# A change to a kernel

A Trainium2 kernel in Tile for eight cores. Each change is traced through the code before it is run; then its result is given, and at the end why.

## The inputs

From the reference program:

~~~python
kernel_name = 'mk_seq_preln_d1_jaxref_r4_3eaa76'
~~~

The reference program's inputs, by name, type and shape, before any split over the cores:

~~~text
L0_attn_x: bfloat16 [8, 1024, 256]
L0_attn_Win0: bfloat16 [768, 256]
L0_attn_bin0: bfloat16 [768]
L0_attn_Wout0: bfloat16 [256, 256]
L0_attn_bout0: bfloat16 [256]
L0_attn_Win1: bfloat16 [768, 256]
L0_attn_bin1: bfloat16 [768]
L0_attn_Wout1: bfloat16 [256, 256]
L0_attn_bout1: bfloat16 [256]
L0_attn_Win2: bfloat16 [768, 256]
L0_attn_bin2: bfloat16 [768]
L0_attn_Wout2: bfloat16 [256, 256]
L0_attn_bout2: bfloat16 [256]
L0_ffn_routing_W: bfloat16 [8, 256]
L0_ffn_expert_bias: bfloat16 [8]
L0_ffn_sW1: bfloat16 [256, 128]
L0_ffn_sb1: bfloat16 [128]
L0_ffn_sW2: bfloat16 [128, 256]
L0_ffn_sb2: bfloat16 [256]
L0_ffn_rW1: bfloat16 [8, 256, 128]
L0_ffn_rb1: bfloat16 [8, 128]
L0_ffn_rW2: bfloat16 [8, 128, 256]
L0_ffn_rb2: bfloat16 [8, 256]
~~~

## The kernel

This version passes the check below.

~~~python
import concourse.bass as bass
import concourse.tile as tile
from concourse import mybir
from concourse.masks import make_identity
DT = mybir.dt
BF, F16, F32, FR = DT.bfloat16, DT.float16, DT.float32, DT.float32r
A = mybir.AluOpType
AF = mybir.ActivationFunctionType
AX = mybir.AxisListType
SCALE = 1.0 / (32.0 ** 0.5)
EPS = 1e-5
def input_shard_spec():
    return {"L0_attn_x": (("core_a", "core_b", "hbm"), None, None)}
class Level:
    pass
def kernel(tc, ins, outs):
    nc = tc.nc
    x = ins["L0_attn_x"]
    out = outs[0]
    every = nc.dram_tensor("every_rows", [8, 8, 128, 256], BF)
    from contextlib import ExitStack
    es = ExitStack()
    with es:
        cst = es.enter_context(tc.tile_pool(name="cst", bufs=1))
        wrk = es.enter_context(tc.tile_pool(name="wrk", bufs=2))
        ldes = ExitStack()
        pmm = es.enter_context(tc.tile_pool(name="pmm", bufs=2, space=bass.MemoryType.PSUM))
        pS = es.enter_context(tc.tile_pool(name="pS", bufs=2, space=bass.MemoryType.PSUM))
        pA = es.enter_context(tc.tile_pool(name="pA", bufs=1, space=bass.MemoryType.PSUM))
        ld = ldes.enter_context(tc.tile_pool(name="ld", bufs=1))
        def mmt(shape, dt=F32):
            return pmm.tile(shape, dt, tag="mm", name="mm")
        nc.scalar.preload_act_table_set("natural_log_exp_and_others")
        xt = cst.tile([128, 8, 256], BF, name="xt")
        xr = x[0].rearrange("(t p) d -> p t d", p=128)
        nc.sync.dma_start(out=xt[:, 0:4], in_=xr[:, 0:4])
        wn = []
        for l in range(3):
            w = ld.tile([128, 6, 256], BF, name=f"wn{l}")
            (nc.scalar if l == 0 else nc.sync).dma_start(
                out=w[:], in_=ins[f"L0_attn_Win{l}"][:, :].rearrange("(n p) m -> p n m", p=128))
            wo = ld.tile([128, 2, 256], BF, name=f"won{l}")
            nc.sync.dma_start(
                out=wo[:], in_=ins[f"L0_attn_Wout{l}"][:, :].rearrange("(n p) m -> p n m", p=128))
            wn.append((w, wo))
        brow = ld.tile([33, 128], BF, name="brow")
        for l in range(3):
            nc.sync.dma_start(out=brow[6 * l:6 * l + 6], in_=ins[f"L0_attn_bin{l}"][:].rearrange("(r c) -> r c", c=128))
            nc.sync.dma_start(out=brow[18 + 2 * l:20 + 2 * l], in_=ins[f"L0_attn_bout{l}"][:].rearrange("(r c) -> r c", c=128))
        nc.sync.dma_start(out=brow[24:25], in_=ins["L0_ffn_sb1"][:].rearrange("(r c) -> r c", c=128))
        nc.sync.dma_start(out=brow[25:33], in_=ins["L0_ffn_rb1"][:, :])
        bo2row = cst.tile([1, 256], BF, name="bo2row")
        nc.sync.dma_start(out=bo2row[:], in_=ins["L0_attn_bout2"][:].rearrange("(r c) -> r c", r=1))
        nc.sync.dma_start(out=xt[:, 4:8], in_=xr[:, 4:8])
        w1 = cst.tile([128, 9, 2, 128], BF, name="w1")
        nc.sync.dma_start(out=w1[:, 0], in_=ins["L0_ffn_sW1"][:, :].rearrange("(m p) h -> p m h", p=128))
        nc.sync.dma_start(out=w1[:, 1:9], in_=ins["L0_ffn_rW1"][:, :, :].rearrange("e (m p) h -> p e m h", p=128))
        w2 = cst.tile([128, 9, 256], BF, name="w2")
        nc.sync.dma_start(out=w2[:, 0], in_=ins["L0_ffn_sW2"][:, :])
        nc.sync.dma_start(out=w2[:, 1:9], in_=ins["L0_ffn_rW2"][:, :, :].rearrange("e h d -> h e d"))
        b2 = cst.tile([9, 256], BF, name="b2")
        nc.sync.dma_start(out=b2[0:8], in_=ins["L0_ffn_rb2"][:, :])
        nc.sync.dma_start(out=b2[8:9], in_=ins["L0_ffn_sb2"][:].rearrange("(r c) -> r c", r=1))
        rwn = ld.tile([8, 256], BF, name="rwn")
        nc.sync.dma_start(out=rwn[:], in_=ins["L0_ffn_routing_W"][:, :])
        ebb = cst.tile([128, 8], BF, name="ebb")
        nc.sync.dma_start(out=ebb[:], in_=ins["L0_ffn_expert_bias"][:].rearrange("(r c) -> r c", r=1).broadcast_to([128, 8]))
        idf = cst.tile([128, 128], F32, name="idf")
        make_identity(nc, idf[:])
        idb = cst.tile([128, 128], BF, name="idb")
        nc.vector.tensor_copy(idb[:], idf[:])
        ones_b = cst.tile([128, 128], BF, name="ones_b")
        nc.vector.memset(ones_b[:], 1.0)
        ones_f = cst.tile([128, 32], F32, name="ones_f")
        nc.vector.memset(ones_f[:], 1.0)
        ones_h = cst.tile([128, 32], F16, name="ones_h")
        nc.vector.memset(ones_h[:], 1.0)
        epst = cst.tile([128, 1], F32, name="epst")
        nc.vector.memset(epst[:], EPS)
        half = cst.tile([128, 8], F32, name="half")
        nc.vector.memset(half[:], 0.5)
        sel = cst.tile([8, 8, 128], BF, name="sel")
        nc.vector.tensor_copy(sel[:], idb[0:8, 0:8].unsqueeze(2).broadcast_to([8, 8, 128]))
        shp = []
        for g in range(2):
            s = cst.tile([128, 4, 4, 32], BF, name=f"shp{g}")
            nc.vector.memset(s[:], 0.0)
            shp.append(s)
        xTh = cst.tile([128, 2, 512], FR, tag="curh1", name="xTh")
        xTl = cst.tile([128, 2, 512], FR, tag="curl1", name="xTl")
        mv = cst.tile([128, 4, 2], F32, name="mv")
        for t in range(4):
            st = wrk.tile([128, 6], F32, name="st")
            nc.vector.bn_stats(st[:], xt[:, t])
            nc.vector.bn_aggr(mv[:, t], st[:])
        rstd = cst.tile([128, 4], F32, name="rstd")
        mh = cst.tile([128, 4], F32, name="mh")
        nc.vector.memset(mh[:], -0.5)
        ve = cst.tile([128, 4], F32, name="ve")
        nc.vector.tensor_scalar(ve[:], mv[:, :, 1], EPS, None, A.add)
        nc.gpsimd.tensor_tensor(rstd[:], ve[:], mh[:], A.pow)
        xn = ld.tile([128, 4, 256], F32, name="xn")
        for t in range(4):
            nc.vector.tensor_scalar(xn[:, t], xt[:, t], mv[:, t, 0:1], rstd[:, t:t + 1], A.subtract, A.mult)
        for m in range(2):
            ps = mmt([128, 512])
            for t in range(4):
                nc.tensor.transpose(ps[:, 128 * t:128 * t + 128], xn[:, t, 128 * m:128 * m + 128], idf[:])
            nc.scalar.copy(xTh[:, m], ps[:])
            nc.vector.tensor_tensor(xTl[:, m], ps[:], xTh[:, m].bitcast(F32), A.subtract)
        bT = cst.tile([128, 33], F32, name="bT")
        wT, woT, bo = [None] * 3, [None] * 3, [None] * 2
        psb = mmt([128, 64], BF)
        nc.tensor.transpose(psb[:, 0:33], brow[:], idb[0:33, 0:33])
        nc.vector.tensor_copy(bT[:], psb[:, 0:33])
        def prep_win(l):
            w, _ = wn[l]
            t_ = (ld if l == 0 else cst).tile([128, 2, 768], FR, name=f"wT{l}")
            wT[l] = t_
            def half(m):
                ps = mmt([128, 1024], BF)
                for n in range(6):
                    nc.tensor.transpose(ps[:, 128 * n:128 * n + 128], w[:, n, 128 * m:128 * m + 128], idb[:])
                (nc.vector.tensor_copy if m else nc.scalar.copy)(t_[:, m], ps[:, 0:768])
            return [lambda m=m: half(m) for m in range(2)]
        def prep_wout(l):
            _, wo = wn[l]
            to = cst.tile([128, 2, 256], FR, name=f"woT{l}")
            woT[l] = to
            def go():
                ps = mmt([128, 1024], BF)
                for m in range(2):
                    for n in range(2):
                        nc.tensor.transpose(ps[:, 256 * m + 128 * n:256 * m + 128 * n + 128],
                                            wo[:, n, 128 * m:128 * m + 128], idb[:])
                nc.vector.tensor_copy(to[:], ps[:, 0:512])
            def bias():
                bv = cst.tile([128, 2, 2], FR, name=f"bv{l}")
                nc.vector.tensor_copy(bv[:], bT[:, 6 * l + 4:6 * l + 6].unsqueeze(2).broadcast_to([128, 2, 2]))
                b_ = cst.tile([128, 2], F32, name=f"boe{l}")
                ps = mmt([128, 2, 2])
                for n in range(2):
                    for m in range(2):
                        nc.tensor.matmul(ps[:, n], lhsT=to[:, m, 128 * n:128 * n + 128], rhs=bv[:, m], start=m == 0, stop=m == 1)
                nc.vector.tensor_tensor(b_[:], ps[:, :, 0], bT[:, 18 + 2 * l:20 + 2 * l], A.add)
                bo[l] = b_
            def bias2():
                bv2 = ld.tile([128, 2, 128], FR, name="bv2")
                nc.vector.tensor_copy(bv2[:], bT[:, 16:18].unsqueeze(2).broadcast_to([128, 2, 128]))
                ps = mmt([128, 256])
                for m in range(2):
                    nc.tensor.matmul(ps[:], lhsT=bv2[:, m], rhs=to[:, m], start=m == 0, stop=False)
                nc.tensor.matmul(ps[:], lhsT=ones_b[0:1, :], rhs=bo2row[:], start=False, stop=True)
                nc.vector.tensor_copy(bo2[:], ps[:])
                psr = mmt([128, 64], BF)
                for m in range(2):
                    nc.tensor.transpose(psr[:, 8 * m:8 * m + 8], rwn[:, 128 * m:128 * m + 128], idb[0:8, 0:8])
                nc.vector.tensor_copy(rwT[:], psr[:, 0:16])
            return [go, bias if l < 2 else bias2]
        bo2 = cst.tile([128, 256], F32, name="bo2")
        rwT = cst.tile([128, 2, 8], BF, name="rwT")
        def split(hi, lo, ps, bias=None):
            if bias is None:
                nc.scalar.copy(hi, ps)
                nc.vector.tensor_tensor(lo, ps, hi.bitcast(F32), A.subtract)
            else:
                nc.scalar.activation(hi, ps, AF.Identity, bias=bias)
                nc.vector.scalar_tensor_tensor(lo, ps, bias, hi.bitcast(F32), A.add, A.subtract)
        geo = [
            dict(C=128, S=64, rows=512, blocks=[(0, 512)], vbase=[64 * c for c in range(7)], sb=[(0, 4), (4, 7)]),
            dict(C=256, S=192, rows=832, blocks=[(0, 512), (512, 320)],
                 vbase=[192 * c + 128 * t for c in range(4) for t in range(2)], sb=[(0, 2), (2, 4)]),
            dict(C=512, S=448, rows=960, blocks=[(0, 512), (512, 448)],
                 vbase=[448 * c + 128 * t for c in range(2) for t in range(4)], sb=[(0, 1), (1, 2)]),
        ]
        L = []
        for l in range(3):
            R = geo[l]["rows"]
            QK = F32 if l == 0 else FR
            nv = len(geo[l]["vbase"])
            d = dict(geo[l])
            d["qh"] = cst.tile([128, 2, R], QK, tag=f"qh{l % 2}", name="qh")
            d["kh"] = cst.tile([128, 2, R], QK, tag=f"kh{l % 2}", name="kh")
            if l:
                d["ql"] = cst.tile([128, 2, R], FR, tag=f"ql{l % 2}", name="ql")
                d["kl"] = cst.tile([128, 2, R], FR, tag=f"kl{l % 2}", name="kl")
            d["V"] = cst.tile([128, nv, 256], F32 if l == 0 else BF, tag=f"V{l % 2}", name="V")
            if l == 1:
                d["Vl"] = cst.tile([128, nv, 256], BF, tag="Vl", name="Vl")
            d["cur"] = (xTh, xTl) if l == 0 else tuple(
                cst.tile([128, 2, 1024], FR, tag=f"cur{x_}{l - 1}", name="cur") for x_ in "hl")
            L.append(d)
        def qkv_items(l, bi):
            d = L[l]
            b0, bn = d["blocks"][bi]
            curs = d["cur"]
            def qk(n):
                ps = mmt([128, 512])
                i = 0
                for cur in curs:
                    for m in range(2):
                        nc.tensor.matmul(ps[:, 0:bn], lhsT=wT[l][:, m, 128 * n:128 * n + 128],
                                         rhs=cur[:, m, b0:b0 + bn], start=i == 0, stop=i == 3)
                        i += 1
                g = n % 2
                bias = bT[:, 6 * l + n:6 * l + n + 1] if n < 2 else None
                nm = "q" if n < 2 else "k"
                hi = d[nm + "h"][:, g, b0:b0 + bn]
                if l == 0:
                    if bias is not None:
                        nc.vector.tensor_scalar(hi, ps[:, 0:bn], bias, None, A.add)
                    else:
                        nc.scalar.copy(hi, ps[:, 0:bn])
                else:
                    split(hi, d[nm + "l"][:, g, b0:b0 + bn], ps[:, 0:bn], bias)
            def vv(vis):
                ps = mmt([128, 2, 256])
                for x_, vi in enumerate(vis):
                    vb = d["vbase"][vi]
                    i = 0
                    for cur in curs:
                        for m in range(2):
                            nc.tensor.matmul(ps[:, x_], lhsT=cur[:, m, vb:vb + 128], rhs=wT[l][:, m, 512:768],
                                             start=i == 0, stop=i == 3)
                            i += 1
                nn = len(vis)
                vs = d["V"][:, vis[0]:vis[0] + nn]
                nc.scalar.copy(vs, ps[:, 0:nn])
                if l == 1:
                    nc.vector.tensor_tensor(d["Vl"][:, vis[0]:vis[0] + nn], ps[:, 0:nn], vs, A.subtract)
            vl = [vi for vi, vb in enumerate(d["vbase"]) if (vb + 128 <= b0 + bn) and (bi == 0 or vb + 128 > b0)]
            its = [lambda n=n: qk(n) for n in (0, 2, 1, 3)]
            for i in range(0, len(vl), 2):
                its.append(lambda v=vl[i:i + 2]: vv(v))
            return its
        units = [(l, s, g) for l in range(3) for s in range(2) for g in range(2)]
        US = {}
        def ugeo(u):
            l, s, g = u
            d = L[l]
            c0, c1 = d["sb"][s]
            chs = list(range(c0, c1))
            return l, s, g, d, chs, d["C"], d["S"], len(chs) * d["C"], d["C"] // 128
        def p1_items(u):
            l, s, g, d, chs, C, S, W, nkt = ugeo(u)
            st = US[u] = {}
            qh, kh = d["qh"], d["kh"]
            c0 = chs[0]
            if l == 0:
                us = [[(c - c0, 128 * (c - c0), S * c, S * c) for c in chs]]
            elif l == 1:
                us = [[(2 * (c - c0) + t, 256 * t, S * c + 128 * t, S * c) for t in range(2)] for c in chs]
            else:
                us = [[(t, 0, S * c0 + 128 * t, S * c0)] for t in range(4)]
            def go(un, p):
                if "mx" not in st:
                    st["mx"] = wrk.tile([128, 4, 4], F32, name="mx")
                tiles = [mmt([128, 512]) for _ in range(2)]
                for ui, (qt, col, q0, k0) in enumerate(un):
                    for hh in range(2):
                        r = slice(64 * p + 32 * hh, 64 * p + 32 * hh + 32)
                        nc.tensor.matmul(tiles[hh][:, col:col + C], lhsT=qh[r, g, q0:q0 + 128],
                                         rhs=kh[r, g, k0:k0 + C], start=ui == 0, stop=ui == len(un) - 1)
                q0 = un[0][0]
                for hh in range(2):
                    nc.vector.tensor_reduce(
                        st["mx"][:, q0:q0 + len(un), 2 * p + hh],
                        tiles[hh][:, 0:len(un) * C].rearrange("q (t k) -> q t k", k=C),
                        axis=AX.X, op=A.max, negate=True)
            return [lambda un=un, p=p: go(un, p) for un in us for p in range(2)]
        def shift(u):
            l, s, g, d, chs, C, S, W, nkt = ugeo(u)
            st = US[u]
            nqt = W // 128
            sh, mx = shp[g], st["mx"]
            nc.vector.tensor_copy(sh[:, 0:nqt, :, 0], mx[:, 0:nqt])
            nc.vector.tensor_tensor(sh[:, 0:nqt, :, 1], mx[:, 0:nqt], sh[:, 0:nqt, :, 0], A.subtract)
            pt = mmt([128, 512], BF)
            for t in range(nqt):
                nc.tensor.transpose(pt[:, 128 * t:128 * t + 128], sh[:, t].rearrange("p h r -> p (h r)"), idb[:])
            shT = st["shT"] = wrk.tile([128, 512], BF, name="shT")
            nc.vector.tensor_copy(shT[:, 0:W], pt[:, 0:W])
        def p2(u, kt, p):
            l, s, g, d, chs, C, S, W, nkt = ugeo(u)
            st = US[u]
            if p == 0:
                st["P", kt] = wrk.tile([128, 4, 512], [F32, F16, BF][l], tag="P", name="P")
            P = st["P", kt]
            ps = pS.tile([128, 2, 512], F32, tag="S", name="S2")
            terms = [(d["kh"], d["qh"])] if l == 0 else [(d["kh"], d["qh"]), (d["kh"], d["ql"]), (d["kl"], d["qh"])]
            for ti, (ka, qa) in enumerate(terms):
                for ci, c in enumerate(chs):
                    for hh in range(2):
                        r = slice(64 * p + 32 * hh, 64 * p + 32 * hh + 32)
                        nc.tensor.matmul(ps[:, hh, C * ci:C * ci + C],
                                         lhsT=ka[r, g, S * c + 128 * kt:S * c + 128 * kt + 128],
                                         rhs=qa[r, g, S * c:S * c + C],
                                         start=ti == 0 and ci == 0, stop=False)
            for hh in range(2):
                r = slice(64 * p + 32 * hh, 64 * p + 32 * hh + 32)
                nc.tensor.matmul(ps[:, hh, 0:W], lhsT=ones_b[r, :], rhs=st["shT"][r, 0:W], start=False, stop=True)
            nc.scalar.activation(P[:, 2 * p:2 * p + 2, 0:W], ps[:, :, 0:W], AF.Exp, scale=SCALE)
        def pv(u, kt):
            l, s, g, d, chs, C, S, W, nkt = ugeo(u)
            st = US[u]
            if kt == 0:
                st["aO"] = pA.tile([128, 512], F32, tag="aO", name="aO")
                st["aS"] = pA.tile([128, 512], F32, tag="aS", name="aS")
            aO, aS, P = st["aO"], st["aS"], st["P", kt]
            ones = [ones_f, ones_h, ones_b][l]
            for j in range(4):
                nc.tensor.matmul(aS[32 * j:32 * j + 32, 0:W], lhsT=ones[:, 0:32], rhs=P[:, j, 0:W],
                                 start=kt == 0, stop=kt == nkt - 1, tile_position=(0, 32 * j))
            vs = [d["V"], d["Vl"]] if l == 1 else [d["V"]]
            for vi_, Vx in enumerate(vs):
                for ci, c in enumerate(chs):
                    for j in range(4):
                        nc.tensor.matmul(aO[32 * j:32 * j + 32, C * ci:C * ci + C],
                                         lhsT=Vx[:, (c * nkt + kt), 128 * g + 32 * j:128 * g + 32 * j + 32],
                                         rhs=P[:, j, C * ci:C * ci + C],
                                         start=kt == 0 and vi_ == 0 and ci == 0,
                                         stop=kt == nkt - 1 and vi_ == len(vs) - 1 and ci == len(chs) - 1,
                                         tile_position=(0, 32 * j))
            if kt == nkt - 1:
                rinv = wrk.tile([128, 512], F32, name="rinv", bufs=1)
                nc.scalar.activation(rinv[:, 0:W], aS[:, 0:W], AF.Ln)
                nc.scalar.activation(rinv[:, 0:W], rinv[:, 0:W], AF.Exp, scale=-1.0)
                oh = wrk.tile([128, 512], FR, tag=f"oh{g}", name="oh", bufs=1)
                if l < 2:
                    of = wrk.tile([128, 512], F32, name="of", bufs=1)
                    ol = wrk.tile([128, 512], FR, tag=f"ol{g}", name="ol", bufs=1)
                    nc.vector.tensor_tensor(of[:, 0:W], aO[:, 0:W], rinv[:, 0:W], A.mult)
                    nc.gpsimd.tensor_copy(oh[:, 0:W], of[:, 0:W])
                    nc.gpsimd.tensor_tensor(ol[:, 0:W], of[:, 0:W], oh[:, 0:W].bitcast(F32), A.subtract)
                    st["O"] = (oh, ol)
                else:
                    nc.vector.tensor_tensor(oh[:, 0:W], aO[:, 0:W], rinv[:, 0:W], A.mult)
                    st["O"] = (oh,)
        def outproj_items(l, s):
            W = ugeo((l, s, 0))[7]
            nh, nl = L[l + 1]["cur"]
            def go(n):
                On = [US[l, s, g]["O"] for g in range(2)]
                ps = mmt([128, 512])
                i = 0
                for ti in range(2):
                    for m in range(2):
                        nc.tensor.matmul(ps[:, 0:W], lhsT=woT[l][:, m, 128 * n:128 * n + 128],
                                         rhs=On[m][ti][:, 0:W], start=i == 0, stop=i == 3)
                        i += 1
                o0 = 512 * s
                split(nh[:, n, o0:o0 + W], nl[:, n, o0:o0 + W], ps[:, 0:W], bo[l][:, n:n + 1])
            return [lambda n=n: go(n) for n in range(2)]
        FS = {}
        def ffn1(si, t):
            if t == 0:
                FS["x1"] = ffn.tile([128, 4, 256], F32, name="x1", bufs=1)
                FS["hT"] = ffn.tile([128, 2, 512], BF, name="hT")
                FS["cT"] = ffn.tile([9, 512], BF, name="cT")
            x1, hT, cT = FS["x1"], FS["hT"], FS["cT"]
            On = [US[2, si, g]["O"] for g in range(2)]
            ps = mmt([128, 256])
            for m in range(2):
                nc.tensor.matmul(ps[:], lhsT=On[m][0][:, 128 * t:128 * t + 128], rhs=woT[2][:, m],
                                 start=m == 0, stop=m == 1)
            xb = ffn.tile([128, 256], F32, name="xb")
            nc.gpsimd.tensor_tensor(xb[:], xt[:, 4 * si + t], bo2[:], A.add)
            nc.vector.tensor_tensor(x1[:, t], ps[:], xb[:], A.add)
            st = ffn.tile([128, 6], F32, name="st2")
            m2 = ffn.tile([128, 2], F32, name="m2")
            nc.vector.bn_stats(st[:], x1[:, t])
            nc.vector.bn_aggr(m2[:], st[:])
            r2 = ffn.tile([128, 1], F32, name="r2")
            nc.scalar.activation(r2[:], m2[:, 1:2], AF.Ln, bias=epst[:])
            nc.scalar.activation(r2[:], r2[:], AF.Exp, scale=-0.5)
            hb = ffn.tile([128, 256], BF, name="hb")
            nc.vector.tensor_scalar(hb[:], x1[:, t], m2[:, 0:1], r2[:], A.subtract, A.mult)
            FS["hb", t] = hb
        def ffn2(si, t):
            x1, hT, cT, hb = FS["x1"], FS["hT"], FS["cT"], FS["hb", t]
            pt = mmt([128, 512], BF)
            for m in range(2):
                nc.tensor.transpose(pt[:, 128 * m:128 * m + 128], hb[:, 128 * m:128 * m + 128], idb[:])
            nc.vector.tensor_copy(hT[:, :, 128 * t:128 * t + 128], pt[:, 0:256].rearrange("p (m c) -> p m c", m=2))
            lg = mmt([128, 8])
            for m in range(2):
                nc.tensor.matmul(lg[:], lhsT=hT[:, m, 128 * t:128 * t + 128], rhs=rwT[:, m], start=m == 0, stop=m == 1)
            lo_ = ffn.tile([128, 8], F32, name="lo_")
            nc.vector.tensor_tensor(lo_[:], lg[:], ebb[:], A.add)
            top = ffn.tile([128, 8], F32, name="top")
            nc.vector.max(top[:], lo_[:])
            ab = ffn.tile([128, 8], F32, name="ab")
            nc.scalar.activation(ab[:], lo_[:], AF.Abs)
            nc.scalar.activation(ab[:], ab[:], AF.Exp, scale=-1.0)
            nc.scalar.activation(ab[:], ab[:], AF.Ln, bias=1.0)
            sp = ffn.tile([128, 8], F32, name="sp")
            nc.vector.scalar_tensor_tensor(sp[:], lo_[:], 0.0, ab[:], A.max, A.add)
            sq = ffn.tile([128, 8], F32, name="sq")
            nc.gpsimd.tensor_tensor(sq[:], sp[:], half[:], A.pow)
            cc = ffn.tile([128, 16], BF, name="cc")
            nc.vector.memset(cc[:, 8:16], 1.0)
            nc.vector.scalar_tensor_tensor(cc[:, 0:8], lo_[:], top[:, 1:2], sq[:], A.is_ge, A.mult)
            FS["cc", t] = cc
        def ffn3(si, t):
            pc = mmt([128, 128], BF)
            nc.tensor.transpose(pc[0:9, :], FS["cc", t][:, 0:9], idb[:])
            nc.vector.tensor_copy(FS["cT"][:, 128 * t:128 * t + 128], pc[0:9, :])
        def ffnH(e):
            hT, cT = FS["hT"], FS["cT"]
            if e == 0:
                FS["H"] = ffn.tile([128, 9, 512], BF, name="H", bufs=1)
            H = FS["H"]
            ps = mmt([128, 512])
            for m in range(2):
                nc.tensor.matmul(ps[:], lhsT=w1[:, e, m], rhs=hT[:, m], start=m == 0, stop=m == 1)
            nc.scalar.activation(H[:, e], ps[:], AF.Silu, bias=bT[:, 24 + e:25 + e])
        def ffnC(e):
            H, cT = FS["H"], FS["cT"]
            pb = mmt([128, 512])
            nc.tensor.matmul(pb[:], lhsT=sel[:, e - 1], rhs=cT[0:8, :], start=True, stop=True)
            nc.vector.tensor_tensor(H[:, e], pb[:], H[:, e], A.mult)
        def ffny(si, t):
            if t == 0:
                FS["yo"] = ffn.tile([128, 4, 256], BF, name="yo")
            yo, H, x1 = FS["yo"], FS["H"], FS["x1"]
            ps = mmt([128, 256])
            ts_ = slice(128 * t, 128 * t + 128)
            nc.tensor.matmul(ps[:], lhsT=FS["cT"][:, ts_], rhs=b2[:], start=True, stop=False)
            for e in range(9):
                nc.tensor.matmul(ps[:], lhsT=H[:, e, ts_], rhs=w2[:, e], start=False, stop=e == 8)
            nc.vector.tensor_tensor(yo[:, t], ps[:], x1[:, t], A.add)
            pc_ = 4 * si + t
            inc = cc_.remote_dma_broadcast_einops(every[pc_], yo[:, t], remote_sem=cc_.sems[pc_], repeat="R p f -> S R p f")
            cc_.wait_inc(cc_.sems[pc_], inc, acquire=[every[pc_]])
            nc.sync.dma_start(out=out[:, 128 * pc_:128 * pc_ + 128, :], in_=every[pc_])
        def ffn_items(si):
            its = []
            for t in range(4):
                its.append(lambda t=t: ffn1(si, t))
                if t:
                    its.append(lambda t=t - 1: ffn2(si, t))
                if t > 1:
                    its.append(lambda t=t - 2: ffn3(si, t))
            its.append(lambda: ffn2(si, 3))
            its.append(lambda: ffn3(si, 2))
            def hall():
                for e in range(9):
                    ffnH(e)
                    if e == 1:
                        ffn3(si, 3)
                    if e > 2:
                        ffnC(e - 2)
                nc.scalar.preload_act_table_set("natural_log_exp_and_others")
                for e in (7, 8):
                    ffnC(e)
            its.append(hall)
            its += [lambda t=t: ffny(si, t) for t in range(4)]
            return its
        cc_ = es.enter_context(tc.collective(replica_groups=[list(range(8))], shared_outs=[every[i] for i in range(8)], sems=8))
        ENG = mybir.EngineType
        with tc.manual_schedule(engines={ENG.PE, ENG.Activation}):
            for f in prep_win(0) + qkv_items(0, 0) + p1_items(units[0]):
                f()
            pend = []
            for i, u in enumerate(units):
                l, s, g, d, chs, C, S, W, nkt = ugeo(u)
                side = []
                if i == 0:
                    side += prep_wout(0) + prep_win(1)
                if i == 1:
                    side += prep_wout(1) + prep_win(2) + prep_wout(2)
                nxt = p1_items(units[i + 1]) if i + 1 < len(units) else []
                if i == 3:
                    ldes.close()
                    ffn = es.enter_context(tc.tile_pool(name="ffn", bufs=2, reuse_waits="tile"))
                aux = []
                if i >= 2 and i % 2 == 0 and i <= 8:
                    ll, ss = divmod(i // 2 - 1, 2)
                    aux = outproj_items(ll, ss) + qkv_items(ll + 1, ss)
                if i == 10:
                    F = ffn_items(0)
                    aux = F[:-5]
                if i == 11:
                    aux = F[-5:]
                shift(u)
                pairs = [(kt, p) for kt in range(nkt) for p in range(2)]
                n = len(pairs)
                k1 = 0
                for k, (kt, p) in enumerate(pairs):
                    p2(u, kt, p)
                    if pend and (p == 0):
                        pv(*pend.pop(0))
                    if p == 1:
                        pend.append((u, kt))
                    a_, b_ = (len(nxt) * k) // n, (len(nxt) * (k + 1)) // n
                    for f in nxt[a_:b_]:
                        f()
                    sd = side + aux if n == 2 else aux
                    lo_k = 1 if n > 2 else 0
                    if k >= lo_k:
                        a_, b_ = (len(sd) * (k - lo_k)) // (n - lo_k), (len(sd) * (k - lo_k + 1)) // (n - lo_k)
                        for f in sd[a_:b_]:
                            f()
            pv(*pend.pop(0))
            for f in ffn_items(1):
                f()
~~~

## The check

Each version is built for the chip and then run in the instruction-level simulator with its race detector on. The run must end, and the outputs must be finite and agree with the reference within bounds. A version can fail by a data race, a semaphore race, a deadlock, NaN or inf, wrong values, a read of memory that it has not written, or a refusal by the build. The simulator fills memory that was never written with NaN and refuses most reads of bytes that still belong to an earlier tile. Tile gives a tile its slot at its first write; tiles of one tag take their slots in the order in which the code first writes them, while other ready work may be reordered; a deadlock over slots is found when the kernel is built.

## Change 1, to the kernel above

~~~diff
--- before.py
+++ after.py
@@ -25,8 +25,7 @@
         wrk = es.enter_context(tc.tile_pool(name="wrk", bufs=2))
         ldes = ExitStack()
         pmm = es.enter_context(tc.tile_pool(name="pmm", bufs=2, space=bass.MemoryType.PSUM))
-        pS = es.enter_context(tc.tile_pool(name="pS", bufs=2, space=bass.MemoryType.PSUM))
-        pA = es.enter_context(tc.tile_pool(name="pA", bufs=1, space=bass.MemoryType.PSUM))
+        pS = es.enter_context(tc.tile_pool(name="pS", bufs=3, space=bass.MemoryType.PSUM))
         ld = ldes.enter_context(tc.tile_pool(name="ld", bufs=1))
         def mmt(shape, dt=F32):
             return pmm.tile(shape, dt, tag="mm", name="mm")
@@ -52,15 +51,6 @@
         bo2row = cst.tile([1, 256], BF, name="bo2row")
         nc.sync.dma_start(out=bo2row[:], in_=ins["L0_attn_bout2"][:].rearrange("(r c) -> r c", r=1))
         nc.sync.dma_start(out=xt[:, 4:8], in_=xr[:, 4:8])
-        w1 = cst.tile([128, 9, 2, 128], BF, name="w1")
-        nc.sync.dma_start(out=w1[:, 0], in_=ins["L0_ffn_sW1"][:, :].rearrange("(m p) h -> p m h", p=128))
-        nc.sync.dma_start(out=w1[:, 1:9], in_=ins["L0_ffn_rW1"][:, :, :].rearrange("e (m p) h -> p e m h", p=128))
-        w2 = cst.tile([128, 9, 256], BF, name="w2")
-        nc.sync.dma_start(out=w2[:, 0], in_=ins["L0_ffn_sW2"][:, :])
-        nc.sync.dma_start(out=w2[:, 1:9], in_=ins["L0_ffn_rW2"][:, :, :].rearrange("e h d -> h e d"))
-        b2 = cst.tile([9, 256], BF, name="b2")
-        nc.sync.dma_start(out=b2[0:8], in_=ins["L0_ffn_rb2"][:, :])
-        nc.sync.dma_start(out=b2[8:9], in_=ins["L0_ffn_sb2"][:].rearrange("(r c) -> r c", r=1))
         rwn = ld.tile([8, 256], BF, name="rwn")
         nc.sync.dma_start(out=rwn[:], in_=ins["L0_ffn_routing_W"][:, :])
         ebb = cst.tile([128, 8], BF, name="ebb")
@@ -280,62 +270,65 @@
                 nc.tensor.transpose(pt[:, 128 * t:128 * t + 128], sh[:, t].rearrange("p h r -> p (h r)"), idb[:])
             shT = st["shT"] = wrk.tile([128, 512], BF, name="shT")
             nc.vector.tensor_copy(shT[:, 0:W], pt[:, 0:W])
-        def p2(u, kt, p):
+        def p2(u, kt):
             l, s, g, d, chs, C, S, W, nkt = ugeo(u)
             st = US[u]
-            if p == 0:
-                st["P", kt] = wrk.tile([128, 4, 512], [F32, F16, BF][l], tag="P", name="P")
-            P = st["P", kt]
-            ps = pS.tile([128, 2, 512], F32, tag="S", name="S2")
+            P = st["P", kt] = (ld.tile([128, 4, 512], F32, tag="P0", name="P", bufs=2) if l == 0
+                               else wrk.tile([128, 4, 512], [F32, F16, BF][l], tag="P", name="P", bufs=5))
+            ps = [pS.tile([128, 2, 512], F32, tag="S", name="S2") for _ in range(2)]
             terms = [(d["kh"], d["qh"])] if l == 0 else [(d["kh"], d["qh"]), (d["kh"], d["ql"]), (d["kl"], d["qh"])]
             for ti, (ka, qa) in enumerate(terms):
                 for ci, c in enumerate(chs):
-                    for hh in range(2):
-                        r = slice(64 * p + 32 * hh, 64 * p + 32 * hh + 32)
-                        nc.tensor.matmul(ps[:, hh, C * ci:C * ci + C],
+                    for j in range(4):
+                        r = slice(32 * j, 32 * j + 32)
+                        nc.tensor.matmul(ps[j // 2][:, j % 2, C * ci:C * ci + C],
                                          lhsT=ka[r, g, S * c + 128 * kt:S * c + 128 * kt + 128],
                                          rhs=qa[r, g, S * c:S * c + C],
                                          start=ti == 0 and ci == 0, stop=False)
-            for hh in range(2):
-                r = slice(64 * p + 32 * hh, 64 * p + 32 * hh + 32)
-                nc.tensor.matmul(ps[:, hh, 0:W], lhsT=ones_b[r, :], rhs=st["shT"][r, 0:W], start=False, stop=True)
-            nc.scalar.activation(P[:, 2 * p:2 * p + 2, 0:W], ps[:, :, 0:W], AF.Exp, scale=SCALE)
-        def pv(u, kt):
+            for j in range(4):
+                r = slice(32 * j, 32 * j + 32)
+                nc.tensor.matmul(ps[j // 2][:, j % 2, 0:W], lhsT=ones_b[r, :], rhs=st["shT"][r, 0:W], start=False, stop=True)
+            for p in range(2):
+                nc.scalar.activation(P[:, 2 * p:2 * p + 2, 0:W], ps[p][:, :, 0:W], AF.Exp, scale=SCALE)
+        def pv(u, hf):
             l, s, g, d, chs, C, S, W, nkt = ugeo(u)
             st = US[u]
-            if kt == 0:
-                st["aO"] = pA.tile([128, 512], F32, tag="aO", name="aO")
-                st["aS"] = pA.tile([128, 512], F32, tag="aS", name="aS")
-            aO, aS, P = st["aO"], st["aS"], st["P", kt]
+            if hf == 0:
+                st["oh"] = wrk.tile([128, 512], FR, tag=f"oh{g}", name="oh", bufs=1)
+                st["O"] = (st["oh"],)
+                if l < 2:
+                    st["ol"] = wrk.tile([128, 512], FR, tag=f"ol{g}", name="ol", bufs=1)
+                    st["O"] = (st["oh"], st["ol"])
+            q0, q1 = 256 * hf, min(256 * hf + 256, W)
+            w = q1 - q0
+            cs = [(max(q0, C * ci), min(q1, C * ci + C), c) for ci, c in enumerate(chs) if C * ci < q1 and C * ci + C > q0]
+            acc = mmt([128, 512])
             ones = [ones_f, ones_h, ones_b][l]
-            for j in range(4):
-                nc.tensor.matmul(aS[32 * j:32 * j + 32, 0:W], lhsT=ones[:, 0:32], rhs=P[:, j, 0:W],
-                                 start=kt == 0, stop=kt == nkt - 1, tile_position=(0, 32 * j))
             vs = [d["V"], d["Vl"]] if l == 1 else [d["V"]]
-            for vi_, Vx in enumerate(vs):
-                for ci, c in enumerate(chs):
-                    for j in range(4):
-                        nc.tensor.matmul(aO[32 * j:32 * j + 32, C * ci:C * ci + C],
-                                         lhsT=Vx[:, (c * nkt + kt), 128 * g + 32 * j:128 * g + 32 * j + 32],
-                                         rhs=P[:, j, C * ci:C * ci + C],
-                                         start=kt == 0 and vi_ == 0 and ci == 0,
-                                         stop=kt == nkt - 1 and vi_ == len(vs) - 1 and ci == len(chs) - 1,
-                                         tile_position=(0, 32 * j))
-            if kt == nkt - 1:
-                rinv = wrk.tile([128, 512], F32, name="rinv", bufs=1)
-                nc.scalar.activation(rinv[:, 0:W], aS[:, 0:W], AF.Ln)
-                nc.scalar.activation(rinv[:, 0:W], rinv[:, 0:W], AF.Exp, scale=-1.0)
-                oh = wrk.tile([128, 512], FR, tag=f"oh{g}", name="oh", bufs=1)
-                if l < 2:
-                    of = wrk.tile([128, 512], F32, name="of", bufs=1)
-                    ol = wrk.tile([128, 512], FR, tag=f"ol{g}", name="ol", bufs=1)
-                    nc.vector.tensor_tensor(of[:, 0:W], aO[:, 0:W], rinv[:, 0:W], A.mult)
-                    nc.gpsimd.tensor_copy(oh[:, 0:W], of[:, 0:W])
-                    nc.gpsimd.tensor_tensor(ol[:, 0:W], of[:, 0:W], oh[:, 0:W].bitcast(F32), A.subtract)
-                    st["O"] = (oh, ol)
-                else:
-                    nc.vector.tensor_tensor(oh[:, 0:W], aO[:, 0:W], rinv[:, 0:W], A.mult)
-                    st["O"] = (oh,)
+            for kt in range(nkt):
+                P = st["P", kt]
+                for j in range(4):
+                    nc.tensor.matmul(acc[32 * j:32 * j + 32, 256:256 + w], lhsT=ones[:, 0:32], rhs=P[:, j, q0:q1],
+                                     start=kt == 0, stop=False, tile_position=(0, 32 * j))
+                for vi_, Vx in enumerate(vs):
+                    for ci, (x0, x1_, c) in enumerate(cs):
+                        for j in range(4):
+                            nc.tensor.matmul(acc[32 * j:32 * j + 32, x0 - q0:x1_ - q0],
+                                             lhsT=Vx[:, (c * nkt + kt), 128 * g + 32 * j:128 * g + 32 * j + 32],
+                                             rhs=P[:, j, x0:x1_], start=False,
+                                             stop=kt == nkt - 1 and vi_ == len(vs) - 1 and ci == len(cs) - 1,
+                                             tile_position=(0, 32 * j))
+            rinv = wrk.tile([128, 256], F32, name="rinv")
+            nc.scalar.activation(rinv[:, 0:w], acc[:, 256:256 + w], AF.Ln)
+            nc.scalar.activation(rinv[:, 0:w], rinv[:, 0:w], AF.Exp, scale=-1.0)
+            oh = st["oh"][:, q0:q1]
+            if l < 2:
+                of = wrk.tile([128, 256], F32, name="of")
+                nc.vector.tensor_tensor(of[:, 0:w], acc[:, 0:w], rinv[:, 0:w], A.mult)
+                nc.gpsimd.tensor_copy(oh, of[:, 0:w])
+                nc.gpsimd.tensor_tensor(st["ol"][:, q0:q1], of[:, 0:w], oh.bitcast(F32), A.subtract)
+            else:
+                nc.vector.tensor_tensor(oh, acc[:, 0:w], rinv[:, 0:w], A.mult)
         def outproj_items(l, s):
             W = ugeo((l, s, 0))[7]
             nh, nl = L[l + 1]["cur"]
@@ -461,46 +454,75 @@
         with tc.manual_schedule(engines={ENG.PE, ENG.Activation}):
             for f in prep_win(0) + qkv_items(0, 0) + p1_items(units[0]):
                 f()
+            quads = [(u, kt) for u in units for kt in range(geo[u[0]]["C"] // 128)]
+            start = {}
+            for qi, (u, kt) in enumerate(quads):
+                start.setdefault(u, qi)
+            NQ = len(quads)
+            pos = [[] for _ in range(NQ + 1)]
+            shift(units[0])
+            def at(p, items, w=1):
+                n = len(items)
+                for i_, f in enumerate(items):
+                    pos[p + (i_ * w) // n].append(f)
+            at(0, prep_wout(0) + prep_win(1))
+            at(1, prep_wout(1) + prep_win(2) + prep_wout(2))
+            for i, u in enumerate(units[1:], 1):
+                a_, n = start[u], geo[u[0]]["C"] // 128
+                its = lambda u=u: p1_items(u)
+                if u[0] == 0:
+                    p_ = a_ - 1
+                elif u[1:] == (0, 0):
+                    p_ = None
+                else:
+                    p_ = max(a_ - n - 1, start[u[0], u[1], 0] - n if u[2] == 0 else 0)
+                u_ = u
+                if p_ is not None:
+                    at(p_, p1_items(u_), min(n, a_ - p_))
+            for l, s_ in ((0, 0), (0, 1), (1, 0), (1, 1)):
+                e_ = start[l, s_, 1] + geo[l]["C"] // 128
+                its = outproj_items(l, s_) + qkv_items(l + 1, s_)
+                if s_ == 0:
+                    nx = start[l + 1, 0, 0]
+                    at(nx - 1, its)
+                    at(nx - 1, p1_items((l + 1, 0, 0)))
+                else:
+                    at(e_, its, 2)
+            def closeld():
+                nonlocal ffn, w1, w2, b2
+                ldes.close()
+                ffn = es.enter_context(tc.tile_pool(name="ffn", bufs=2, reuse_waits="tile"))
+                w1 = ffn.tile([128, 9, 2, 128], BF, name="w1", bufs=1)
+                nc.sync.dma_start(out=w1[:, 0], in_=ins["L0_ffn_sW1"][:, :].rearrange("(m p) h -> p m h", p=128))
+                nc.sync.dma_start(out=w1[:, 1:9], in_=ins["L0_ffn_rW1"][:, :, :].rearrange("e (m p) h -> p e m h", p=128))
+                w2 = ffn.tile([128, 9, 256], BF, name="w2", bufs=1)
+                nc.sync.dma_start(out=w2[:, 0], in_=ins["L0_ffn_sW2"][:, :])
+                nc.sync.dma_start(out=w2[:, 1:9], in_=ins["L0_ffn_rW2"][:, :, :].rearrange("e h d -> h e d"))
+                b2 = ffn.tile([9, 256], BF, name="b2", bufs=1)
+                nc.sync.dma_start(out=b2[0:8], in_=ins["L0_ffn_rb2"][:, :])
+                nc.sync.dma_start(out=b2[8:9], in_=ins["L0_ffn_sb2"][:].rearrange("(r c) -> r c", r=1))
+            ffn = w1 = w2 = b2 = None
+            F0 = ffn_items(0)
+            at(start[2, 1, 0] + 1, F0, 7)
             pend = []
-            for i, u in enumerate(units):
-                l, s, g, d, chs, C, S, W, nkt = ugeo(u)
-                side = []
-                if i == 0:
-                    side += prep_wout(0) + prep_win(1)
-                if i == 1:
-                    side += prep_wout(1) + prep_win(2) + prep_wout(2)
-                nxt = p1_items(units[i + 1]) if i + 1 < len(units) else []
-                if i == 3:
-                    ldes.close()
-                    ffn = es.enter_context(tc.tile_pool(name="ffn", bufs=2, reuse_waits="tile"))
-                aux = []
-                if i >= 2 and i % 2 == 0 and i <= 8:
-                    ll, ss = divmod(i // 2 - 1, 2)
-                    aux = outproj_items(ll, ss) + qkv_items(ll + 1, ss)
-                if i == 10:
-                    F = ffn_items(0)
-                    aux = F[:-5]
-                if i == 11:
-                    aux = F[-5:]
-                shift(u)
-                pairs = [(kt, p) for kt in range(nkt) for p in range(2)]
-                n = len(pairs)
-                k1 = 0
-                for k, (kt, p) in enumerate(pairs):
-                    p2(u, kt, p)
-                    if pend and (p == 0):
-                        pv(*pend.pop(0))
-                    if p == 1:
-                        pend.append((u, kt))
-                    a_, b_ = (len(nxt) * k) // n, (len(nxt) * (k + 1)) // n
-                    for f in nxt[a_:b_]:
-                        f()
-                    sd = side + aux if n == 2 else aux
-                    lo_k = 1 if n > 2 else 0
-                    if k >= lo_k:
-                        a_, b_ = (len(sd) * (k - lo_k)) // (n - lo_k), (len(sd) * (k - lo_k + 1)) // (n - lo_k)
-                        for f in sd[a_:b_]:
-                            f()
-            pv(*pend.pop(0))
-            for f in ffn_items(1):
+            for qi, (u, kt) in enumerate(quads):
+                if qi == start[1, 1, 0]:
+                    closeld()
+                p2(u, kt)
+                done = pend
+                pend = []
+                for f in done[:1]:
+                    f()
+                lst = pos[qi]
+                for f in lst[:len(lst) // 2]:
+                    f()
+                for f in done[1:]:
+                    f()
+                for f in lst[len(lst) // 2:]:
+                    f()
+                if kt == geo[u[0]]["C"] // 128 - 1:
+                    pend = [lambda u=u: pv(u, 0), lambda u=u: pv(u, 1)]
+                if qi + 1 < NQ and quads[qi + 1][1] == 0:
+                    shift(quads[qi + 1][0])
+            for f in pend + ffn_items(1):
                 f()
~~~

### Trace

1. Hunks, in order.
- `pS` goes from bufs=2 to 3, and `pA` is gone.
- `w1`, `w2`, `b2` leave `cst`.
- `p2` handles four heads at once in two `S` tiles. P comes from `ld` tag `P0` (layer 0) or from `wrk` tag `P`, bufs=5.
- `pv(u, hf)` works on a 256-column half, with sums and outputs in one `mm` bank. `rinv` and `of` become [128, 256].
- The driver is replaced by `quads`, `pos`, `at(...)` and `closeld()`, which opens `ffn` and loads `w1`, `w2`, `b2` there.

2. PSUM space. `pmm` takes 2 banks. Each `S` tile is 2*512*4 = 4096 B, so three of them take 6 banks. The total is 8 of 8, which fits exactly.

3. SBUF space in bytes per partition.
- `cst`: xt 4096, small constants 1824, sel and shp 4096, four cur tags 32768, statistics and bT 288, wT1/wT2 and woT 18432, biases, bo2 and rwT 1184, q/k tags 30720 + 26624, V tags 15360. The sum is 135392.
- `wrk`: st 64, mx 128, shT 2048, P 20480, rinv 2048, of 2048, oh 4096, ol 4096. The sum is 35008.
- `ld`: wn and won 12288, brow and rwn 768, xn 4096, wT0 6144, bv2 1024, P0 16384. The sum is 40704.
- The total is 211104, against about 208 KiB (what the Trainium skill's SBUF page leaves on trn2), so about 1,700 B are free. `ffn` later holds about 36928 B, less than `ld` did. Space holds, narrowly.

4. The shared bank in `pv`. Is one `start` enough for sums and outputs? For each j, the ones matmul at kt 0 writes partitions 32j..32j+31, columns 256.., with `start=kt == 0`. By the Trainium skill's PSUM page, this clears the written bits of the whole bank on that quadrant. The V matmuls then use `start=False` on columns 0..w-1: the first overwrites and later ones add. Chunk column ranges x0..x1_ are disjoint. For layer 0, W=512, hf=1, chunks 2 and 3 give 256..384 and 384..512. For s=1, W=384 and w=128. The accumulation is right.

5. Row tiles in `p2`. Head j reads partitions 32j and writes `ps[j // 2][:, j % 2]`, so each row tile has its own bank. The `start` flag falls once per bank. With three slots, the second quad's second tile waits for the Exp of the first quad's first tile, which is issued earlier on ACT. No slot cycle appears there.

6. Run the position tables. `geo` gives nkt = 1, 2, 4, so `quads` has 4 + 8 + 16 = 28 entries. The starts are: layer 0 at 0,1,2,3; layer 1 at 4,6,8,10; layer 2 at 12,16,20,24. Layer 0 units place p1 at a_-1, that is at 0, 1 and 2, after `qkv_items(0, 0)`. That is in order.

7. Unit (1,0,1). Here a_=6 and n=2. The line is `p_ = max(a_ - n - 1, start[u[0], u[1], 0] - n if u[2] == 0 else 0)`. With g=1 the second argument is 0, so p_ = 3 and the width is min(2, 3) = 2. Its four items go two to pos[3] and two to pos[4].
Who writes layer 1's `qh` and `kh`? `qkv_items(1, 0)` does, placed by `at(nx - 1, its)` with nx = start[1,0,0] = 4, so in pos[3]. Which stands first in that list? The loop over `units[1:]` runs in full before `for l, s_ in ((0, 0), ...)`, and `at` appends. So pos[3] is: p1(1,0,1) twice, outproj(0,0) twice, qkv(1,0), p1(1,0,0).

8. Follow qi=3 to the end. `lst[:len(lst) // 2]` starts at the head, so the first item runs `nc.tensor.matmul(tiles[hh]..., lhsT=qh[r, g, q0:q0 + 128], rhs=kh[r, g, k0:k0 + C])` with layer 1's tiles, g=1. Does any earlier line write them? `L.append(d)` only creates the tiles. Tags qh1 and kh1 belong to layer 1 alone (l % 2 = 1), and the only writer is `qk(n)` in `qkv_items`, later in the same list. Tile derives dependencies from the traced order, so the read has no writer before it and the later write comes after it. PE is in the manual schedule as well, so nothing moves the matmul back. The matmul takes bytes never written, which are NaN in the simulator.

9. Unit (2,0,1) shows the same: a_=16, n=4 gives p_=11, and qkv(2,0) is appended to pos[11] afterwards. For (1,1,0), p_=6 and qkv(1,1) sits in pos[4] and pos[5], so that one is in order.

10. Output projection of (0,1). e_=4 and the width is 2. The items are 2 outproj, 4 qk and 2 vv, so four go to pos[4], behind two p1 items. The list has six entries and its first half is p1, p1, outproj n=0. The driver runs `done[:1]` (pv half 0), that half of the list, and only then `done[1:]` (pv half 1). The outproj reads `On[m][ti][:, 0:W]` with W=384, while columns 256..383 of unit (0,1,1)'s new `oh1` and `ol1` tiles are written only by half 1. This is a second read of unwritten bytes or of an earlier tile's bytes, met later.

11. `closeld` at qi=8. P0's last reader is pv of (0,1,1) at qi=4, and the wn and won readers sit in pos[0] and pos[1]. `ffn_items(0)` begins at position 21, after the loads are traced. `nonlocal` finds names assigned in `kernel`. Nothing fails here.

12. Weighing. The first fault met is step 8, which holds on every schedule: PE reads layer 1's q and k for group 1 before any write. Step 10 adds a later fault of the same kind. NaN further on would be a consequence. A build stop over a tile read before it has a slot is possible, but less likely than the report of an unwritten read. The forecast is a read of memory never written.

Verdict before the run: it reads memory that it has not written, or goes out of bounds (chance of passing: 3 in 100).

### Result

The version read memory that it had not written, or went out of bounds.

~~~text
concourse.bass_interp.WorkerFailure: Worker process crashed during simulation: 1 (exit code 1), 2 (exit code 1), 3 (exit code 1), 4 (exit code 1), 5 (exit code 1), 6 (exit code 1), 7 (exit code 1), 8 (exit code 1)
Worker 1 raised RuntimeError: Attempt to read data for sbuf tensor qh_212 (id: 44) accessed memory that's uninitialized
(The other workers' errors are in this exception's `raised`, and on stderr.)
~~~

## Trying a fix

Step 8 found it: `qh_212` (id: 44) is a `qh` tile, read while uninitialized on all eight workers. Steps 9 and 10 give its siblings, mended too. `outproj_items(l, 0)` also moves ahead of the `pv` that reuses `oh0`.

~~~diff
--- before.py
+++ after.py
@@ -476,5 +476,5 @@
                     p_ = None
                 else:
-                    p_ = max(a_ - n - 1, start[u[0], u[1], 0] - n if u[2] == 0 else 0)
+                    p_ = max(a_ - n - 1, start[u[0], u[1], 0] - n if u[2] == 0 else start[u[0], 0, 0])
                 u_ = u
                 if p_ is not None:
@@ -485,5 +485,6 @@
                 if s_ == 0:
                     nx = start[l + 1, 0, 0]
-                    at(nx - 1, its)
+                    at(e_, its[:2])
+                    at(nx - 1, its[2:])
                     at(nx - 1, p1_items((l + 1, 0, 0)))
                 else:
@@ -512,12 +513,5 @@
                 done = pend
                 pend = []
-                for f in done[:1]:
-                    f()
-                lst = pos[qi]
-                for f in lst[:len(lst) // 2]:
-                    f()
-                for f in done[1:]:
-                    f()
-                for f in lst[len(lst) // 2:]:
+                for f in done + pos[qi]:
                     f()
                 if kt == geo[u[0]]["C"] // 128 - 1:
~~~

Group 1's p1 now starts at 4 and 12, after qkv at 3 and 11. Both `pv` halves precede every list, and outproj(0,0) and outproj(1,0) run at 2 and 8, before `oh0` is rewritten at 3 and 10. Counts and space are unchanged; `mx` never needs a third live tile. The untried shared bank in `pv` and the reloaded FFN weights remain the risk, a modest one. Chance of passing: 84 in 100.

The patched version passed the check.

The run confirms that the patched order passes; no run tested a hunk alone, and it was not run on a chip. The patch cures the fault. It gives up running list items between the two `pv` halves at every position, although only `pos[4]` and `pos[12]` need the new order. No run showed a fault that called for moving `outproj_items(l, 0)`. "on all eight workers" goes beyond the message: all eight crashed, but only Worker 1's error is printed.

## Why change 1 failed

The deciding rule is Tile's: dependencies follow the traced order, so a read with no earlier writer gets no write to wait for. Before the change, `aux` ran the projections at i=2, and p1 of (1,0,0) and (1,0,1) came in `nxt` at i=3 and i=4.

A chip would be exposed too (not run). PE would multiply leftover SBUF bytes, and the `mx` entries that the two early items of (1,0,1) fill would be arbitrary. The same shift enters sums and outputs, so it largely cancels unless Exp overflows, underflows or meets NaN. Nothing cancels in step 10's early projection, which would multiply leftover bytes into layer 1's input.

The trace in hindsight. The forecast was right, by the right cause. Steps 7 and 8 decided it. The space sum recounts to 211104 bytes, with about 1,700 free.

Step 11 is false in a detail: "the wn and won readers sit in pos[0] and pos[1]". `prep_win(0)` reads `wn[0]` before the quad loop; both places still precede `closeld` at qi=8.

Step 10's second fault is real in the code but was not reached in the run. The patched version does not have it, because it runs `done + pos[qi]`. The result settles step 12's doubt about a build stop: the build went through and simulation began.

To carry over. When a driver is rewritten to append work items to per-position lists, list each position in append order and check that every projection stands before the score items reading its tiles. Check also that a list split around pending work leaves no reader ahead of the half that writes its columns.
